# A change to a kernel

A Trainium2 kernel in raw Bass for eight cores. Each change is traced through the code before it is run; then its result is given, and at the end why.

## The inputs

The reference program's inputs, by name, type and shape, before any split over the cores:

~~~text
L0_attn_a_x: float32 [8, 512, 128]
L0_attn_a_qkv_w: float32 [384, 128]
L0_attn_a_qkv_b: float32 [384]
L0_attn_a_proj_w: float32 [128, 128]
L0_attn_a_proj_b: float32 [128]
L0_attn_b_Wq: float32 [16, 128, 64]
L0_attn_b_Wk: float32 [16, 128, 64]
L0_attn_b_Wv: float32 [16, 128, 64]
L0_attn_b_Wo: float32 [16, 64, 128]
L0_attn_b_bq: float32 [16, 64]
L0_attn_b_bk: float32 [16, 64]
L0_attn_b_bv: float32 [16, 64]
L0_attn_b_bo: float32 [128]
L0_ffn_ln_gamma: float32 [128]
L0_ffn_ln_beta: float32 [128]
L0_ffn_fc1_q: int32 [128, 512]
L0_ffn_fc1_scales: float32 [1, 512]
L0_ffn_fc1_bias: float32 [512]
L0_ffn_fc2_q: int32 [512, 128]
L0_ffn_fc2_scales: float32 [4, 128]
L0_ffn_fc2_bias: float32 [128]
~~~

## The kernel

This version passes the check below. Parts that the changes do not touch are left out, as marked.

~~~python
from contextlib import ExitStack
import numpy as np
import concourse.bass as bass
from concourse import mybir
F32 = mybir.dt.float32
F32R = mybir.dt.float32r
BF16 = mybir.dt.bfloat16
I32 = mybir.dt.int32
ALU = mybir.AluOpType
ACT = mybir.ActivationFunctionType
AX = mybir.AxisListType
CORES = 8
P = 128
D = 128
B, N = 8, 512
TT = N // P
EPS = 1e-5
HA, DA = 16, 8
HL = HA // CORES
NG = 4
GP = 4
# ... lines 22 to 29 stand in the diff
FT = FF // P
FU = 2
NU = N // FU
TU = TT // FU
SCALE_A = float(DA) ** -0.5
# ... lines 35 to 41 stand in the diff
def columns(widths, name):
    names = list(widths)
    start = sum(widths[n] for n in names[:names.index(name)])
    return slice(start, start + widths[name])
def wait(eng, sem, v):
    if v > 0:
        eng.wait_ge(sem, v)
# ... lines 49 to 71 left out
        sem = lambda n: ctx.enter_context(nc.semaphore(f"f_{n}"))
# ... lines 73 to 102 left out
def program(nc, d, out):
    with ExitStack() as ctx:
        sb = lambda n, s, t: ctx.enter_context(nc.sbuf_tensor(n, s, t))
        sem = lambda n: ctx.enter_context(nc.semaphore(n))
        BANKS = ctx.enter_context(nc.psum_tensor("bank", [P, 8, N], F32))
        bank = [BANKS[:, k, :] for k in range(8)]
        C1 = sb("first_consts", [P, sum(FIRST.values())], F32)
        C2 = sb("later_consts", [P, sum(LATER.values())], F32)
        CW = sb("wide_consts", [P, sum(WIDE.values())], F32)
        first = lambda n: C1[:, columns(FIRST, n)]
        later = lambda n: C2[:, columns(LATER, n)]
        wide = lambda n: CW[:, columns(WIDE, n)]
# ... lines 115 to 117 left out
        WO = sb("b_wo", [P, NP, P], F32)
# ... lines 119 to 129 left out
        WL = sb("b_wqk_lo", [P, NP, 2, P], F32R)
        BVW = sb("b_bv_wide", [P, NP, P], F32)
        BOV = sb("b_bo_total", [P, P], F32)
# ... lines 133 to 136 left out
        X = sb("x_own", [P, TT, P], F32)
# ... lines 138 to 150 left out
        NMW = [sb(f"a_neg_max{r}", [P, TT, P], F32) for r in R]
        PR = [sb(f"a_probs{kt}", [P, GP, N], F32) for kt in range(TT)]
# ... lines 153 to 160 left out
        Q2 = [sb(f"b_q2_{r}", [P, 2, N], F32R) for r in R]
        K2 = [sb(f"b_k2_{r}", [P, 2, N], F32R) for r in R]
# ... lines 163 to 170 left out
        XN = [XN0[:], PR[3][:, 0:2, :].rearrange("p b (t d) -> p b t d", t=TT)]
        XT = [XT0[:], PR[3][:, 2:4, :]]
        ROT = [ROT0[:], PR[2][:, 0, :]]
        LESS = [LESS0[:], PR[2][:, 1, :]]
# ... lines 175 to 185 stand in the diff
        P0, P1, P2, DS = PR[0][:, 0:2, :], PR[0][:, 2:4, 0:N - P], PR[1][:, 0:2, :], PR[1][:, 2:4, 0:N - P]
# ... lines 187 to 197 stand in the diff
        first_in = sem("first_in")
        tables_in = sem("tables_in")
# ... lines 200 to 203 left out
        arrived = [sem(f"xa_in{k}") for k in range(NG + 1)]
# ... lines 205 to 214 left out
        bias_total = sem("bias_total")
# ... lines 216 to 230 left out
        xt_copied = sem("a_xt_copied")
        qk_done = sem("a_qk_done")
        v_done = sem("a_v_done")
        rot_done = sem("a_rot_done")
        v_ready = sem("a_v_ready")
        vt_copied = sem("a_vt_copied")
        v_turned = sem("a_v_turned")
        hi_done = sem("a_hi_done")
        lo_done = sem("a_lo_done")
        sel_copied = sem("a_sel_copied")
# ... lines 241 to 249 stand in the diff
        max_added = sem("a_max_added")
        s_filled = sem("a_s_filled")
        exp_done = sem("a_exp_done")
# ... lines 253 to 256 left out
        o_done = sem("a_o_done")
        oc_turned = sem("a_oc_turned")
        oc_copied = sem("a_oc_copied")
# ... lines 260 to 276 left out
        rd_copied = [sem(f"b_rd_copied{r}") for r in R]
# ... lines 278 to 282 left out
        pairs = [(bank[7], bank[6]), (bank[0], bank[1])]
        RD_STEP = 16 * 2 * TT
# ... lines 285 to 307 stand in the diff
            return (bS if i == 0 else bM)[:, qk, :]
        def spread_bank(i):
            return bM[:, 0, :] if i == NP - 2 else bT
        @block.sync
        def _(sp):
            def load_batches(b, n):
# ... lines 314 to 328 stand in the diff
                wait(sp, z_done, i - 1)
                for h in R:
# ... lines 331 to 336 left out
            sp.dma_start(C1[:, 0:split], d["first"][:, 0:split]).then_inc(first_in, 16)
            load_batches(1, 1)
            sp.dma_start(C1[:, split:], d["first"][:, split:]).then_inc(tables_in, 16)
            load_batches(2, 2)
            load_batches(4, 2)
            sp.dma_start(CW[:], d["wide"].partition_broadcast(P)).then_inc(wide_in, 16)
            load_batches(6, 2)
            sp.dma_start(X[:], d["x_own"].rearrange("(t p) d -> p t d", p=P)).then_inc(x_in, 16)
            sp.dma_start(C2[:], d["later"]).then_inc(later_in, 16)
            sp.dma_start(Q1W[:], d["fc1_q"]).then_inc(ffn_w_in, 16)
            sp.dma_start(Q2W[:], d["fc2_q"].rearrange("(f p) n -> p f n", p=P)).then_inc(ffn_w_in, 16)
# ... lines 348 to 355 stand in the diff
                    sp.dma_start(TRI[h * DB:(h + 1) * DB, half], TRIANGLE[half * DB:(half + 1) * DB]).then_inc(halves_in, 16)
            for i in range(NP - 2):
                spread_recip(i)
            for c in range(FU):
                sp.wait_ge(F.x_new, F.count(1, c))
                sp.dma_start(out.rearrange("(t p) d -> p t d", p=P)[:, tiles_of(c), :], X[:, tiles_of(c), :])\
                    .then_inc(stored, 16)
            sp.wait_ge(stored, 16 * FU)
        @block.gpsimd
        def _(pool):
            def root(b):
                if b < B - LATE_BATCHES:
                    pool.wait_ge(a_var_done, b + 1)
                else:
                    late = b - (B - LATE_BATCHES)
                    pool.wait_ge(a_square_by_act, TT * (late + 1))
                    nc.gpsimd.tensor_scalar(a_ve[:, b], a_ve[:, b], 1.0 / D, EPS, ALU.mult, ALU.add).then_inc(a_var_by_pool, 1)
                    pool.wait_ge(a_var_by_pool, late + 1)
                nc.gpsimd.tensor_tensor(a_rstd[:, b], a_ve[:, b], MINUS_HALF[:, 0:TT], ALU.pow).then_inc(a_rstd_done, 1)
            def norm(u, batches=range(BPG)):
# ... lines 376 to 380 left out
                pool.wait_ge(a_rstd_done, BPG * (u + 1))
                for bl in batches:
                    b = u * BPG + bl
                    if u > 1:
                        pool.wait_ge(xt_turned, BEFORE[u] * BPG + bl + 1)
                    for t in range(TT):
# ... lines 387 to 396 stand in the diff
                for _ in w.shape[2:]:
                    zero = zero.unsqueeze(2)
                zero = zero.broadcast_to(list(w.shape))
                nc.gpsimd.tensor_tensor(hi, w, zero, ALU.add).then_inc(w_step, 1)
# ... lines 401 to 403 left out
            def ffn_weights():
                pool.wait_ge(ffn_w_in, 32)
                pool.wait_ge(wide_in, 16)
                nc.gpsimd.tensor_scalar(W1[:], Q1W[:], -128.0, None, ALU.add).then_inc(w_step, 1)
                nc.gpsimd.tensor_scalar(W2[:], Q2W[:], -128.0, None, ALU.add).then_inc(w_step, 1)
                nc.gpsimd.tensor_scalar(B2H[:], wide("b2"), 0.5, None, ALU.mult).then_inc(ffn_ready, 1)
                split.steps += 2
                pool.wait_ge(w_step, split.steps)
                nc.gpsimd.tensor_tensor(W1[:], W1[:], wide("fc1_s"), ALU.mult).then_inc(w_step, 1)
# ... lines 413 to 415 left out
                pool.wait_ge(w_step, split.steps)
# ... lines 417 to 420 left out
            def query_weights_hi(j):
                zero = ZERO[:].unsqueeze(2).unsqueeze(3).broadcast_to([P, 2, 2, P])
                nc.gpsimd.tensor_tensor(WH[:, j:j + 2], WQK[:, j:j + 2], zero, ALU.add).then_inc(w_step, 1)
# ... lines 424 to 430 stand in the diff
                pool.wait_ge(later_in, 16)
                for j in range(NP):
                    last = nc.gpsimd.tensor_copy(BVW[:, j, :], later("bv")[:, j:j + 1].broadcast_to([P, P]))
# ... lines 434 to 473 left out
            def bias_out(layer, c):
                pool.wait_ge(F.xn3_ready, F.count(layer, c))
                pool.wait_ge(bias_total, 1)
                nc.gpsimd.tensor_tensor(X[:, tiles_of(c), :], X[:, tiles_of(c), :],
                                        BOV[:].unsqueeze(1).broadcast_to([P, TU, P]), ALU.add).then_inc(F.x_biased, 1)
# ... lines 479 to 485 left out
            def den_first(i):
                pool.wait_ge(probs_masked, 2 * i + 1)
                wait(pool, den_done, i)
                nc.gpsimd.tensor_tensor(DS, P0[:, :, P:N], P1, ALU.add).then_inc(den_step, 1)
            def den_rest(i):
                pool.wait_ge(probs_masked, 2 * i + 2)
                for k in range(2):
                    pool.wait_ge(den_step, 3 * i + k + 1)
                    cols = slice(P + k * P, N - P)
                    nc.gpsimd.tensor_tensor(DS[:, :, cols], DS[:, :, cols], P2[:, :, k * 3 * P:k * 2 * P + 2 * P],
                                            ALU.add).then_inc(den_step, 1)
            nc.gpsimd.memset(MINUS_HALF[:], -0.5).then_inc(pool_set, 1)
# ... lines 498 to 504 stand in the diff
            for g in range(NG):
                nc.gpsimd.memset(VS[g][:, :, :, DA:DA + 1], 1.0).then_inc(v_set, 1)
            pool.wait_ge(pool_set, 2)
# ... lines 508 to 514 stand in the diff
            root(2 * BPG)
            root(2 * BPG + 1)
            norm(2)
# ... lines 518 to 524 stand in the diff
            for j in range(0, NP, 2):
# ... lines 526 to 550 left out
        def _(pe):
            def turn_x(u, bl):
                if (b := u * BPG + bl) < POOL_FROM:
# ... lines 554 to 568 stand in the diff
                        last = nc.tensor.matmul(pQK[u][k:k + 32, :], first("wqk")[:, rot * 32:(rot + 1) * 32],
                                                XT[SET[u]][:, bl, :], start=True, stop=True)
                last.then_inc(qk_done, 1)
            def project_v(u):
# ... lines 573 to 584 stand in the diff
                last.then_inc(v_turned, 1)
            def select(u, qk):
# ... lines 587 to 610 stand in the diff
                    nc.tensor.matmul(to[:, 0:2 * P], SEL[:, 0:P], SEL[:], start=True, stop=True)
# ... lines 612 to 646 stand in the diff
                                            start=(kt == 0), stop=(kt == TT - 1), skip_group_check=True)
                last.then_inc(pv_done, 1)
# ... lines 649 to 656 stand in the diff
                    last = nc.tensor.matmul(pX[m:m + 32, k * 36:(k + 1) * 36], tokens, first("sel_out"),
                                            start=True, stop=True)
# ... lines 659 to 664 stand in the diff
                    for m in range(TT):
                        rows = slice(m * ROWS, (m + 1) * ROWS)
                        last = nc.tensor.matmul(pX[rows, at:at + ROWS], ON[rows, p, :], IDENT[rows, rows],
                                                start=True, stop=True)
                last.then_inc(oc_turned, 1)
            def project_out(c):
                a, _ = F.banks[c]
# ... lines 672 to 678 stand in the diff
                    t = c + k * FU
# ... lines 680 to 682 left out
            def turn_h(layer, c):
                _, b = F.banks[c]
                pe.wait_ge(F.h_ready, F.count(layer, c))
                if layer == 0:
                    pe.wait_ge(max_reduced, UNITS)
# ... lines 688 to 713 left out
            def turn_xt(layer, c):
                _, b = F.banks[c]
# ... lines 716 to 719 left out
            def values(layer, c, k):
# ... lines 721 to 724 left out
                for half in range(2):
                    to = v_banks[c][k][half][:]
                    w = slice(half * N, (half + 1) * N)
                    if k > 0:
                        pe.wait_ge(F.v_copied, F.count(layer, c, 2 * TU, 2 * k + half - 1))
                    nc.tensor.matmul(to, XTH[:, xt], WVH[:, w], start=True, stop=False)
                    nc.tensor.matmul(to, XTH[:, xt], WVL[:, w], start=False, stop=False)
                    if half == 0:
                        pe.wait_ge(F.xt_lo, F.count(layer, c))
                    nc.tensor.matmul(to, XTL[:, xt], WVH[:, w], start=False, stop=True).then_inc(F.v_mm, 1)
            def sum_bias(j):
# ... lines 736 to 742 stand in the diff
                if i == 1:
                    pe.wait_ge(F.xt_lo, F.count(0, 1))
                elif i > 1:
# ... lines 746 to 825 left out
            def denominators(i):
                wait(pe, recip_done, i)
# ... lines 828 to 849 left out
            warm_up(2)
# ... lines 851 to 867 stand in the diff
                if (u := unit_at(k, "turn_x0")) is not None:
                    turn_x(u, 0)
                if (u := unit_at(k, "turn_x1")) is not None:
# ... lines 871 to 873 left out
                for qk in range(2):
                    if (u := unit_at(k, ("select_q", "select_k")[qk])) is not None:
                        select(u, qk)
                if (u := unit_at(k, "project_v")) is not None:
# ... lines 878 to 914 stand in the diff
                fc1_lo(0, 1, part)
            turn_xt(0, 0)
            fc2(0, 1)
            values(0, 0, 0)
# ... lines 919 to 977 left out
        def _(act):
            def copy_xt(u, bl):
                act.wait_ge(xt_turned, u * BPG + bl + 1)
                wait(act, qk_done, BEFORE[u] + 1)
                wait(act, v_done, BEFORE[u] + 1)
                nc.scalar.activation(XT[SET[u]][:, bl, :], pT[u][bl][:], ACT.Copy).then_inc(xt_copied, 1)
            def mean_late(n):
                b, t = B - LATE_BATCHES + n // TT, n % TT
                act.wait_ge(xa_in[b], 16)
                wait(act, a_mean_by_act, n - 3)
                nc.scalar.activation(OT[:, n % 4 * P:(n % 4 + 1) * P], XA[:, b, t, :], ACT.Copy, scale=-1.0 / D,
                                     accum_out=a_neg_mean[:, b, t:t + 1]).then_inc(a_mean_by_act, 1)
            def square_late(n):
                b, t = B - LATE_BATCHES + n // TT, n % TT
                act.wait_ge(a_mean_by_act, n + 1)
                wait(act, a_square_by_act, n - 3)
                nc.scalar.activation(OCT[:, n % 4 * P:(n % 4 + 1) * P], XA[:, b, t, :], ACT.Square, bias=a_neg_mean[:, b, t:t + 1],
                                     accum_out=a_ve[:, b, t:t + 1]).then_inc(a_square_by_act, 1)
            def copy_vt(u):
                act.wait_ge(v_done, u + 1)
                wait(act, v_turned, u)
                nc.scalar.activation(VT[:], pV[u][0:BPG * 32, :], ACT.Identity, bias=first("bv")[0:BPG * 32])\
                    .then_inc(vt_copied, 1)
            def high(u):
                act.wait_ge(rot_done, u + 1)
                wait(act, sel_done, 2 * (BEFORE[u] + 1))
                nc.scalar.activation(PARTS[SET[u]][0], ROT[SET[u]], ACT.Copy).then_inc(hi_done, 1)
            def less(u, qk):
                act.wait_ge(sel_done, 2 * u + qk + 1)
                wait(act, stacked, 2 * u if qk == 0 else 2 * u + 1)
# ... lines 1008 to 1023 stand in the diff
                nc.scalar.activation(OT[:], pO[:], ACT.Copy).then_inc(ot_copied, 1)
            def copy_rows(g):
                act.wait_ge(oc_turned, g + 1)
                w = BPG * ROWS
                dst = OCT[:].rearrange("p (h n) -> p h n", h=HL)[:, :, g * w:(g + 1) * w]
                nc.scalar.activation(dst, pX[:, 0:HL * w].rearrange("p (h n) -> p h n", h=HL), ACT.Copy)\
                    .then_inc(oc_copied, 1)
            def copy_ht(layer, c):
                _, b = F.banks[c]
# ... lines 1033 to 1036 left out
                nc.scalar.activation(F.HTH[c][:], b[:, 0:NU], ACT.Identity, scale=g, bias=s).then_inc(F.ht_copied, 1)
                nc.scalar.activation(F.HT[c][:], b[:, 0:NU], ACT.Identity, scale=g, bias=s).then_inc(F.ht_copied, 1)
# ... lines 1039 to 1046 left out
            def turn_hi(layer, c):
                _, b = F.banks[c]
# ... lines 1049 to 1056 left out
            def high_b(i, qk):
                dst, bias = ((QH, "bq"), (KH, "bk"))[qk]
# ... lines 1059 to 1062 left out
            def max_rows(i):
                act.wait_ge(nm_turned, i + 1)
                wait(act, st_filled, 3 * (i - 1))
                nc.scalar.activation(MX[i % 2], bT, ACT.Copy).then_inc(max_in, 1)
            def exp_b(i, part):
                act.wait_ge(st_filled, 3 * i + part + 1)
                if part == 0:
                    wait(act, b_pv, 4 * i)
                    wait(act, den_done, i)
                to, src = ((P0, bS), (P1, bL[:, :, 0:N - P]), (P2, bS))[part]
                nc.scalar.activation(to, src, ACT.Exp, scale=SCALE_B).then_inc(b_exp, 1)
            def copy_z(i):
                act.wait_ge(b_pv, TT * (i + 1))
                wait(act, wo_done, i - 1)
                nc.scalar.activation(Z[i % 2], bZ[:], ACT.Copy).then_inc(z_copied, 1)
# ... lines 1078 to 1083 left out
            start = columns(FIRST, "sel_q").start
            nc.scalar.activation(SEL[:], C1[:, start:start + 2 * P], ACT.Copy).then_inc(sel_copied, 1)
            high(0)
# ... lines 1087 to 1097 stand in the diff
                    exp_unit(k)
                if 0 <= (n := k - LAST_STATISTICS) < LATE_BATCHES * TT:
# ... lines 1100 to 1106 left out
                if (u := unit_at(k, "rotate")) is not None:
                    high(u)
                if (u := unit_at(k, "project_v")) is not None:
                    copy_vt(u)
# ... lines 1111 to 1125 stand in the diff
            for t in range(FT):
                silu(0, 1, t)
            turn_hi(0, 0)
            load_table(ACT.Exp)
# ... lines 1130 to 1132 left out
            act.wait_ge(s_filled, UNITS)
# ... lines 1134 to 1159 left out
        def _(dve):
# ... lines 1161 to 1174 left out
            def norm_a(b, tiles=range(TT)):
                u, bl = divmod(b, BPG)
# ... lines 1177 to 1182 left out
            def rotate(u):
                dve.wait_ge(qk_done, u + 1)
                wait(dve, hi_done, BEFORE[u] + 1)
                nc.vector.scalar_tensor_tensor(ROT[SET[u]], pQK[u][:], first("bqk"), first("rot"), ALU.add, ALU.mult)\
                    .then_inc(rot_done, 1)
# ... lines 1188 to 1192 left out
            def values_a(u):
                dve.wait_ge(v_turned, u + 1)
                dve.wait_ge(v_set, 2 * NG)
                src = pV[u][:, 0:TT * BPG * 32].rearrange("p (t b c) -> p t b c", t=TT, b=BPG)[:, :, :, 0:HL * DA]
                for bl in range(BPG):
                    last = nc.vector.tensor_copy(VS[u][:, :, bl * HL:(bl + 1) * HL, 0:DA],
                                                 src[:, :, bl].rearrange("p t (h d) -> p t h d", h=HL))
                last.then_inc(v_ready, 1)
            def stack(u, qk):
# ... lines 1202 to 1213 stand in the diff
                nc.vector.tensor_tensor(QS[g][:], pX[:], QS[g][:].bitcast(F32), ALU.add).then_inc(max_added, 1)
            def finish(g):
                dve.wait_ge(o_turned, 2 * g + 2)
                o = pX[:, 0:4 * 36].rearrange("p (k c) -> p k c", k=4)
                nc.vector.reciprocal(RDA[:], o[:, :, 32:36]).then_inc(o_recip, 1)
                dve.wait_ge(o_recip, g + 1)
                wait(dve, oc_turned, g)
                nc.vector.tensor_tensor(ON[:].rearrange("r h (k d) -> r k h d", d=DA),
                                        o[:, :, 0:32].rearrange("p k (h d) -> p k h d", h=GP),
                                        RDA[:].unsqueeze(3).broadcast_to([P, 4, GP, DA]), ALU.mult).then_inc(o_done, 1)
            def x_middle(c):
                a, _ = F.banks[c]
                dve.wait_ge(F.projected, F.count(0, c))
                dve.wait_ge(x_biased, 1)
                nc.vector.tensor_tensor(X[:, tiles_of(c), :], a[:, 0:NU].rearrange("p (t n) -> p t n", t=TU),
                                        X[:, tiles_of(c), :], ALU.add).then_inc(F.x_mid, 1)
# ... lines 1230 to 1266 left out
            def x_final(layer, c):
                dve.wait_ge(F.fc2_done, F.count(layer, c))
                dve.wait_ge(F.xr_ready, F.count(layer, c))
                nc.vector.scalar_tensor_tensor(X[:, tiles_of(c), :], F.out_banks[c][:, 0:NU].rearrange("p (t n) -> p t n", t=TU),
                                               0.5, F.XR[c][:], ALU.mult, ALU.add).then_inc(F.x_new, 1)
# ... lines 1272 to 1274 left out
            def turn_lo(layer, c):
                _, b = F.banks[c]
                dve.wait_ge(F.xt_hi, F.count(layer, c))
                cut = lambda tensor: tensor[:].rearrange("p (t n) -> p t n", t=TT)[:, tiles_of(c), :]
                nc.vector.tensor_tensor(cut(XTL), b[:, 0:NU].rearrange("p (t n) -> p t n", t=TU),
                                        cut(XTH).bitcast(F32), ALU.subtract).then_inc(F.xt_lo, 1)
# ... lines 1281 to 1289 stand in the diff
                    nc.vector.memset(ONE[h * DB:h * DB + 1].bitcast(F32), 1.0).then_inc(ones_set, 1)
            def low_b(i, qk):
                dst, hi, bias = ((QL, QH, "bq"), (KL, KH, "bk"))[qk]
                dve.wait_ge(b_hi, 2 * i + qk + 1)
                nc.vector.scalar_tensor_tensor(dst[i % 3], projected_b(i, qk), later(bias)[:, i:i + 1],
                                               hi[i % 3].bitcast(F32), ALU.add, ALU.subtract).then_inc(b_lo, 1)
            def reduce_b(i, part):
                dve.wait_ge(sm_filled, 3 * i + part + 1)
                if part == 0:
                    wait(dve, nm_turned, i - 1)
# ... lines 1300 to 1308 left out
            def recip_den(i):
                r = i % 2
                dve.wait_ge(den_done, i + 1)
                wait(dve, rd_copied[r], RD_STEP * (i // 2))
# ... lines 1313 to 1360 left out
            for k in range(-AHEAD, LAST_STEP):
# ... lines 1362 to 1365 left out
                if (u := unit_at(k, "values")) is not None:
                    values_a(u)
                if (u := unit_at(k - 1, "rotate")) is not None:
                    low(u)
# ... lines 1370 to 1389 stand in the diff
            unit_statistics(1, F.stats, F.stats_done)
            statistics(0, 1)
# ... lines 1392 to 1442 left out
def shape_constants():
    half = DA // 2
# ... lines 1445 to 1450 left out
    assert sin.shape[0] == 2 * half
    rot = np.concatenate([np.tile(cos, (2 * HL * BPG, 1)), np.tile(sin, (2 * HL * BPG, 1))], 0).astype(np.float32)
    sel = np.zeros((2, P, P), np.float32)
# ... lines 1454 to 1459 stand in the diff
        for dim in range(DA):
            for qk in range(2):
                for turned in range(2):
                    row = turned * 64 + bl * 32 + qk * HL * DA + hl * DA + dim
                    for term in range(3):
                        sel[qk, row, 32 * p + 1 + term * DA + dim] = 1.0
            mask[0, 32 * p + 1 + DA + dim] = -1.0
# ... lines 1467 to 1473 stand in the diff
    shared = {
        "x_all": c(i["L0_attn_a_x"]),
# ... lines 1476 to 1495 left out
    for core in range(CORES):
# ... lines 1497 to 1499 left out
        wqk = np.stack([w_own, w_own[:, :, turned]]).reshape(2 * 2 * HL * DA, D).T
        bqk = np.stack([np.broadcast_to(x.reshape(-1), (BPG, 2 * HL * DA)) for x in (b_own, b_own[:, :, turned])])
        wv = np.concatenate([w[2, own].reshape(HL * DA, D).T, np.zeros((D, 32 - HL * DA), np.float32)], 1)
        bv = np.zeros((P // 32, 32), np.float32)
        bv[:, 0:HL * DA] = b[2, own].reshape(-1)
        parts = tables | {"wqk": wqk, "wv": wv, "bqk": bqk.reshape(P, 1), "bv": bv.reshape(P, 1)}
        rows = {"bp": i["L0_attn_a_proj_b"], "b2": i["L0_ffn_fc2_bias"],
# ... lines 1507 to 1526 left out
~~~

## The check

Each version is built for the chip and then run in the instruction-level simulator with its race detector on. The run must end, and the outputs must be finite and agree with the reference within bounds. A version can fail by a data race, a semaphore race, a deadlock, NaN or inf, wrong values, a read of memory that it has not written, or a refusal by the build. The simulator fills memory that was never written with NaN and refuses most reads of bytes that still belong to an earlier tile.

## Change 1, to the kernel above

~~~diff
--- before.py
+++ after.py
@@ -22,8 +22,10 @@
 BPG = GP // HL
 ROWS = N // (P // DA)
 TOK = P // DA
-UNITS = NG * GP * TT
-AHEAD = 20
+HALF = GP // 2
+PER = HALF * TT
+UNITS = NG * PER
+AHEAD = 10
 HB, DB = 16, 64
 NP = HB // 2
 FF = 512
@@ -35,7 +37,7 @@
 SCALE_B = float(DB) ** -0.5
 MASKED = -1e30
 R = range(2)
-FIRST = {"wqk": 64, "wv": 32, "bqk": 1, "bv": 1, "mask_q": 1, "mask_k": 1, "ones_k": 1, "sel_out": 36,
+FIRST = {"wqk": 64, "wv": 32, "bqk": 1, "bv": 1, "mask_q": 1, "mask_k": 1, "ones_k": 1, "half": HALF, "sel_out": 36,
          "ident": P, "sel_q": P, "sel_k": P, "rot": N}
 LATER = {"wp": P, "gb": 2, "b1": FT, "bq": NP, "bk": NP, "bv": NP}
 WIDE = {"bp": P, "b2": P, "bo": P, "fc1_s": FF, "fc2_s": FT * P}
@@ -175,11 +177,8 @@
         PARTS = [(PARTS0[:, 0, :], PARTS0[:, 1, :]), (XTH[:], XTL[:])]
         QS = [Q1[g // 2][:, g % 2, :] for g in range(NG)]
         KS = [K1[g // 2][:, g % 2, :] for g in range(NG)]
-        KP = [[Q2[p // 2][:, p % 2, :] for p in range(GP)],
-              [K2[p // 2][:, p % 2, :] for p in range(GP)],
-              [WL[:, 2 * p:2 * p + 2].rearrange("p j q n -> p (j q n)") for p in range(GP)]]
-        KP.append(KP[0])
         slot = [t[r][:, k, :] for t in (Q1, K1, Q2, K2) for r in R for k in range(2)]
+        KP = [slot[8 + 2 * n:10 + 2 * n] for n in (2, 3, 1, 0)]
         QH, QL, KH, KL = (slot[3 * k:3 * k + 3] for k in range(4))
         MX = slot[12:14]
         ONE = slot[14][:, 0:P]
@@ -187,11 +186,13 @@
         Z = [PR[2][:, r, :] for r in R]
         RD = [PR[2][:, 2 + r, :] for r in R]
         VB = XA[:].rearrange("p b t d -> p (b t d)").rearrange("p (t e) -> p t e", t=TT)
-        pM, pS, pO, pX = [bank[0], bank[1], bank[6]], bank[2:4], bank[4], bank[5]
-        pT = [bank[2:4], bank[2:4], [bank[7], bank[7]], [bank[7], bank[7]]]
-        pQK = [bank[4], bank[2], bank[7], bank[7]]
-        pV = [bank[4], bank[4], bank[7], bank[7]]
-        pSel = [(bank[7], bank[5]), (bank[3], bank[2]), (bank[7], bank[7]), (bank[7], bank[7])]
+        pO, pX = bank[4], bank[5]
+        max_slots = [BANKS[:, 0:2, :], BANKS[:, 6:8, :]]
+        score_slots = [BANKS[:, 2:4, :], BANKS[:, 0:2, :]]
+        pT = [bank[2:4], bank[2:4], bank[2:4], [pX, pX]]
+        pQK = [bank[4], bank[2], bank[4], pX]
+        pV = [bank[4], bank[4], pX, pX]
+        pSel = [(bank[7], bank[5]), (bank[3], bank[2]), (pX, pX), (pX, pX)]
         SET = [0, 1, 0, 0]
         BEFORE = [-1, -1, 0, 2]
         bM, bS, bL, bO, bZ, bT, bD = BANKS[:, 0:2, :], BANKS[:, 2:4, :], BANKS[:, 6:8, :], bank[4], bank[5], bank[6], bank[7]
@@ -241,9 +242,7 @@
         sel_done = sem("a_sel_done")
         less_done = sem("a_less_done")
         stacked = sem("a_stacked")
-        pairs_set = sem("a_pairs_set")
-        pairs_in = sem("a_pairs_in")
-        pair_copied = sem("a_pair_copied")
+        padded = sem("a_padded")
         max_filled = sem("a_max_filled")
         max_reduced = sem("a_max_reduced")
         max_turned = sem("a_max_turned")
@@ -285,23 +284,46 @@
         F = FeedForward(nc, ctx, RAW, pairs, (bank[4], bank[2]))
         v_banks = [[pairs[0], pairs[0]], [(bZ, bO), (bZ, bO)]]
         block = ctx.enter_context(nc.Block())
-        STEPS = {'turn_x0': {2: -10, 3: 8}, 'turn_x1': {2: -7, 3: 11}, 'project': {1: -18, 2: -5, 3: 13}, 'rotate': {1: -18, 2: -5, 3: 12}, 'project_v': {0: -18, 1: -13, 2: -2, 3: 14}, 'turn_v': {0: -15, 1: -9, 2: -2, 3: 15}, 'values': {0: -15, 1: -9, 2: -2, 3: 14}, 'select_q': {1: -14, 2: 0, 3: 17}, 'select_k': {1: -12, 2: 4, 3: 20}}
-        LAST_STATISTICS = -AHEAD + 2
+        STEPS = {
+            "turn_x0": {2: -4, 3: 5}, "turn_x1": {2: -3, 3: 6},
+            "project": {1: -9, 2: -2, 3: 8},
+            "rotate": {1: -9, 2: -2, 3: 8},
+            "project_v": {0: -10, 1: -8, 2: 0, 3: 13},
+            "turn_v": {0: -9, 1: -6, 2: 1, 3: 14},
+            "values": {0: -9, 1: -6, 2: 1, 3: 14},
+            "select_q": {1: -7, 2: 2, 3: 9}, "select_k": {1: -6, 2: 3, 3: 11},
+        }
+        TURN = -1
+        PAD = 1
+        OUT = 10
+        ROWS_TURN = 12
+        LAST_STATISTICS = -AHEAD + 1
         LATE_BATCHES = 3
-        LAST_STEP = UNITS + 9
+        LAST_STEP = UNITS + 6
         POOL_FROM = 3
-        BIAS = {UNITS + 3: range(0, 3), UNITS + 5: range(3, NP)}
-        FILL = {UNITS + 7: 6}
-        FFN_STEP = 41
+        BIAS = {UNITS + 1: range(0, 3), UNITS + 3: range(3, NP)}
+        FILL = {UNITS + 4: 6}
+        FFN_STEP = 24
         def unit_at(k, stage):
             return next((u for u, step in STEPS[stage].items() if step == k), None)
         def at_step(k, offset):
-            g, rest = divmod(k - offset, GP * TT)
+            g, rest = divmod(k - offset, PER)
             return g if rest == 0 and 0 <= g < NG else None
-        def after_group(k, steps):
-            return at_step(k, (20 if k >= UNITS else 22) + steps)
-        def score_bank(n):
-            return pS[n % 2] if n < UNITS - GP * TT else (*pS, *pM[0:2])[n % 4]
+        def score_slot(n):
+            return score_slots[0] if n < UNITS - AHEAD else score_slots[n % 2]
+        def turning_freed(k):
+            uses = [(-AHEAD - 1, stacked, 2)]
+            uses += [(g * PER + TURN, max_added, g + 1) for g in range(NG)]
+            uses += [(g * PER + OUT, o_done, g + 1) for g in range(NG)]
+            uses += [(g * PER + ROWS_TURN, oc_copied, g + 1) for g in range(NG)]
+            for u in range(2, NG):
+                uses += [(STEPS["project_v"][u], vt_copied, u + 1), (STEPS["turn_v"][u], v_ready, u + 1),
+                         (STEPS["select_q"][u], stacked, 2 * u + 1), (STEPS["select_k"][u], stacked, 2 * u + 2)]
+            u = NG - 1
+            uses += [(STEPS["turn_x0"][u], xt_copied, BPG * u + 1), (STEPS["turn_x1"][u], xt_copied, BPG * u + 2),
+                     (STEPS["project"][u], rot_done, u + 1)]
+            assert len({step for step, *_ in uses}) == len(uses)
+            return max((use for use in uses if use[0] < k), key=lambda use: use[0])[1:]
         def max_banks(i, part):
             return (bL, bS, bL)[part] if i == 0 else bM
         def projected_b(i, qk):
@@ -314,15 +336,6 @@
                 src = d["x_all"][b:b + n].rearrange("b (p t) d -> p b (t d)", t=TT)
                 dst = XA[:, b:b + n].rearrange("p b t d -> p b (t d)")
                 sp.dma_start(dst, src).then_inc(xa_in[b], 16)
-            def copy_pairs(g):
-                sp.wait_ge(stacked, 2 * g + 2)
-                if g < 3:
-                    sp.wait_ge(pairs_set, g + 1)
-                else:
-                    sp.wait_ge(s_filled, GP * TT)
-                for p in range(GP):
-                    rows = slice(32 * p, 32 * p + 32)
-                    sp.dma_start(KP[g][p][rows].bitcast(F32), KS[g][rows].bitcast(F32)).then_inc(pairs_in, 16)
             def spread_recip(i):
                 r = i % 2
                 sp.wait_ge(recip_done, i + 1)
@@ -348,8 +361,6 @@
             sp.dma_start(WV[:], d["wv_b"]).then_inc(b_w_in, 16)
             sp.dma_start(WO[:], d["wo"].rearrange("(j r) n -> r j n", r=P)).then_inc(b_w_in, 16)
             sp.dma_start(WQK[:], d["wqk_b"]).then_inc(b_w_in, 16)
-            for g in range(1, NG):
-                copy_pairs(g)
             sp.wait_ge(masks_set, 6)
             for half in R:
                 for h in R:
@@ -387,10 +398,6 @@
                         last = nc.gpsimd.tensor_scalar(XN[SET[u]][:, bl, t, :], XA[:, b, t, :], a_neg_mean[:, b, t:t + 1],
                                                        a_rstd[:, b, t:t + 1], ALU.add, ALU.mult)
                     last.then_inc(xn_by_pool, 1)
-            def pairs_zero(g):
-                for p in range(GP):
-                    last = nc.gpsimd.memset(KP[g][p].bitcast(F32), 0.0)
-                last.then_inc(pairs_set, 1)
             def split(w, hi, lo, done):
                 n = split.steps = split.steps + 1
                 zero = ZERO[:]
@@ -424,7 +431,6 @@
             def query_weights_lo(j):
                 split.steps += 1
                 pool.wait_ge(w_step, split.steps)
-                pool.wait_ge(s_filled, 3 * GP * TT)
                 nc.gpsimd.tensor_tensor(WL[:, j:j + 2], WQK[:, j:j + 2], WH[:, j:j + 2].bitcast(F32), ALU.subtract)\
                     .then_inc(wqk_ready, 1)
             def spread_bias():
@@ -498,7 +504,6 @@
             nc.gpsimd.memset(ZERO[:], 0.0).then_inc(pool_set, 1)
             for r in R:
                 nc.gpsimd.memset(NMW[r][:], 0.0).then_inc(nm_set, 1)
-            pairs_zero(0)
             for g in range(NG):
                 nc.gpsimd.memset(VS[g][:], 0.0).then_inc(v_set, 1)
             pool.wait_ge(v_set, NG)
@@ -508,7 +513,6 @@
             for b in range(BPG):
                 root(b)
             pool.wait_ge(xn_ready, BPG)
-            pairs_zero(1)
             for b in range(BPG, 2 * BPG):
                 root(b)
             norm(1, range(1, BPG))
@@ -518,7 +522,6 @@
             bias_x()
             for b in range(3 * BPG, B):
                 root(b)
-            pairs_zero(2)
             norm(3)
             ffn_weights()
             value_weights()
@@ -554,15 +557,21 @@
                     pe.wait_ge(xn_ready, b + 1)
                 else:
                     pe.wait_ge(xn_by_pool, b - POOL_FROM + 1)
-                if u == 1 or u > 1 and bl == 1:
-                    pe.wait_ge(xt_copied, bl + 1 if u == 1 else u * BPG + 1)
-                elif u > 1:
-                    pe.wait_ge(stacked, 2 * u if u == 3 else 1)
+                if u == 1:
+                    pe.wait_ge(xt_copied, bl + 1)
+                elif u == 2:
+                    pe.wait_ge(stacked, 4)
+                elif u == 3:
+                    pe.wait_ge(*turning_freed(STEPS[("turn_x0", "turn_x1")[bl]][u]))
                 for t in range(TT):
                     last = nc.tensor.transpose(pT[u][bl][:, t * P:(t + 1) * P], XN[SET[u]][:, bl, t, :], IDENT)
                 last.then_inc(xt_turned, 1)
             def project(u):
                 pe.wait_ge(xt_copied, BPG * (u + 1))
+                if u == 2:
+                    pe.wait_ge(v_ready, 2)
+                elif u == 3:
+                    pe.wait_ge(*turning_freed(STEPS["project"][u]))
                 for rot in range(2):
                     for bl in range(BPG):
                         k = (rot * BPG + bl) * 32
@@ -573,12 +582,16 @@
                 pe.wait_ge(rot_done, u + 1)
                 if u == 1:
                     pe.wait_ge(v_ready, 1)
+                elif u > 1:
+                    pe.wait_ge(*turning_freed(STEPS["project_v"][u]))
                 for bl in range(BPG):
                     last = nc.tensor.matmul(pV[u][32 * bl:32 * bl + 32, :], first("wv"), XT[SET[u]][:, bl, :],
                                             start=True, stop=True)
                 last.then_inc(v_done, 1)
             def turn_v(u):
                 pe.wait_ge(vt_copied, u + 1)
+                if u > 1:
+                    pe.wait_ge(*turning_freed(STEPS["turn_v"][u]))
                 w = BPG * 32
                 for t in range(TT):
                     last = nc.tensor.transpose(pV[u][:, t * w:(t + 1) * w], VT[:, t * P:(t + 1) * P], IDENT[0:w, 0:w])
@@ -587,24 +600,22 @@
                 pe.wait_ge(hi_done, u + 1)
                 pe.wait_ge(lo_done, u + 1)
                 pe.wait_ge(sel_copied, 1)
-                if u > 1 and qk == 0:
-                    pe.wait_ge(v_ready, u + 1)
-                elif u > 1:
-                    pe.wait_ge(stacked, 2 * u + 1)
+                if u > 1:
+                    pe.wait_ge(*turning_freed(STEPS[("select_q", "select_k")[qk]][u]))
                 rows = SEL[:, qk * P:(qk + 1) * P]
                 for part in range(2):
                     last = nc.tensor.matmul(pSel[u][qk][:], rows, PARTS[SET[u]][part],
                                             start=(part == 0), stop=(part == 1))
                 last.then_inc(sel_done, 1)
             def max_unit(n):
-                g, p, qt = n // (GP * TT), n // TT % GP, n % TT
-                wait(pe, max_reduced, n - 2)
+                g, a, qt = n // PER, n // TT % HALF, n % TT
+                wait(pe, max_reduced, n - 1)
+                pe.wait_ge(padded, HALF * g + a + 1)
                 tokens = slice(qt * P, (qt + 1) * P)
-                if g == 0:
-                    pe.wait_ge(pair_copied, p + 1)
-                else:
-                    pe.wait_ge(pairs_in, 16 * GP * g)
-                nc.tensor.matmul(pM[n % 3][:], QS[g][:, tokens], KP[g][p], start=True, stop=True).then_inc(max_filled, 1)
+                for h in R:
+                    rows = slice(h * 2 * 32, (h + 1) * 2 * 32)
+                    last = nc.tensor.matmul(max_slots[n % 2][:, h, :], QS[g][rows, tokens], KP[g][a][rows], start=True, stop=True)
+                last.then_inc(max_filled, 1)
             def keep_busy(n, to):
                 pe.wait_ge(sel_copied, 1)
                 for _ in range(n):
@@ -612,35 +623,34 @@
             def warm_up(n):
                 pe.wait_ge(nm_set, 2)
                 for _ in range(n):
-                    nc.tensor.matmul(pM[2][:, 0:P], NMW[0][:, 0, :], NMW[0][:, 0, :], start=True, stop=True)
+                    nc.tensor.matmul(bank[6][:, 0:P], NMW[0][:, 0, :], NMW[0][:, 0, :], start=True, stop=True)
             def turn_max(g):
-                pe.wait_ge(max_reduced, (g + 1) * GP * TT)
-                wait(pe, max_added, g)
-                wait(pe, oc_copied, g - 1)
+                pe.wait_ge(max_reduced, (g + 1) * PER)
+                pe.wait_ge(*turning_freed(g * PER + TURN))
                 for qt in range(TT):
                     last = nc.tensor.transpose(pX[:, qt * P:(qt + 1) * P], NMW[g % 2][:, qt, :], IDENT)
                 last.then_inc(max_turned, 1)
             def score_unit(n):
-                g, kt, p = n // (GP * TT), n // GP % TT, n % GP
+                g, kt, a = n // PER, n // HALF % TT, n % HALF
                 pe.wait_ge(max_added, g + 1)
-                if n < 2:
-                    pe.wait_ge(stacked, 4)
-                if n < UNITS - GP * TT + 2:
-                    wait(pe, exp_done, n - 1)
-                elif n < UNITS - GP * TT + 4:
+                if n == 0:
+                    pe.wait_ge(xt_copied, 3 * BPG)
+                if n <= UNITS - AHEAD:
+                    wait(pe, exp_done, n)
+                elif n == UNITS - AHEAD + 1:
                     pe.wait_ge(max_reduced, UNITS)
                 else:
-                    pe.wait_ge(exp_done, n - 3)
-                if g == 0:
-                    pe.wait_ge(pair_copied, GP)
-                else:
-                    pe.wait_ge(pairs_in, 16 * GP * g)
-                nc.tensor.matmul(score_bank(n)[:], KP[g][p][:, kt * P:(kt + 1) * P], QS[g], start=True, stop=True)\
-                    .then_inc(s_filled, 1)
+                    pe.wait_ge(exp_done, n - 1)
+                for h in R:
+                    rows = slice(h * 2 * 32, (h + 1) * 2 * 32)
+                    last = nc.tensor.matmul(score_slot(n)[:, h, :], KP[g][a][rows, kt * P:(kt + 1) * P], QS[g][rows],
+                                            start=True, stop=True)
+                last.then_inc(s_filled, 1)
             def pv(g, kt):
-                pe.wait_ge(exp_done, (g * TT + kt + 1) * GP)
+                pe.wait_ge(exp_done, (g * TT + kt + 1) * HALF)
                 if kt == 0:
                     pe.wait_ge(v_ready, max(g + 1, 2))
+                    pe.wait_ge(rot_done, max(g + 1, 3))
                     wait(pe, ot_copied, g)
                 for p in range(GP):
                     last = nc.tensor.matmul(pO[32 * p:32 * p + 32, :], VS[g][:, kt, p, :], PR[kt][:, p, :],
@@ -649,8 +659,7 @@
             def turn_out(g, half):
                 if half == 0:
                     pe.wait_ge(ot_copied, g + 1)
-                    pe.wait_ge(max_added, min(g + 2, NG))
-                    wait(pe, oc_copied, g)
+                    pe.wait_ge(*turning_freed(g * PER + OUT))
                 for j in range(half * TOK // 2, (half + 1) * TOK // 2):
                     m, k = 32 * (j % 4), j // 4
                     tokens = OT[:, j % TT * P + k:(j % TT + 1) * P:TOK // TT]
@@ -659,6 +668,7 @@
                 last.then_inc(o_turned, 1)
             def turn_rows(g):
                 pe.wait_ge(o_done, g + 1)
+                pe.wait_ge(*turning_freed(g * PER + ROWS_TURN))
                 for p in range(GP):
                     bl, hl = divmod(p, HL)
                     at = (hl * BPG + bl) * ROWS
@@ -672,7 +682,7 @@
                 pe.wait_ge(oc_copied, NG // FU * (c + 1))
                 pe.wait_ge(later_in, 16)
                 if c == 0:
-                    pe.wait_ge(stacked, 2 * NG)
+                    pe.wait_ge(max_reduced, UNITS)
                 else:
                     pe.wait_ge(exp_done, UNITS)
                 for k in range(TU):
@@ -736,7 +746,7 @@
                 pe.wait_ge(bias_wide, 1)
                 pe.wait_ge(b_w_in, 48)
                 pe.wait_ge(exp_done, UNITS)
-                nc.tensor.matmul(pS[1][:, 0:P], BVW[:, j, :], WO[:, j, :], start=(j == 0), stop=(j == NP - 1))\
+                nc.tensor.matmul(bank[3][:, 0:P], BVW[:, j, :], WO[:, j, :], start=(j == 0), stop=(j == NP - 1))\
                     .then_inc(bias_sum, 1)
             def project_b(i, qk):
                 pe.wait_ge(wqk_ready, i // 2 + 1)
@@ -851,17 +861,17 @@
             turn_x(0, 1)
             warm_up(3)
             project(0)
-            keep_busy(20, pM[2])
+            keep_busy(20, bank[6])
             select(0, 0)
             select(0, 1)
             turn_x(1, 0)
-            keep_busy(6, pM[2])
+            keep_busy(6, bank[6])
             turn_x(1, 1)
-            keep_busy(10, pM[2])
+            keep_busy(10, bank[6])
             for k in range(-AHEAD, LAST_STEP):
                 if k + AHEAD < UNITS:
                     max_unit(k + AHEAD)
-                if k < -4:
+                if k < -2:
                     keep_busy(2, pX)
                 if 0 <= k < UNITS:
                     score_unit(k)
@@ -878,37 +888,37 @@
                     project_v(u)
                 if (u := unit_at(k, "turn_v")) is not None:
                     turn_v(u)
-                if (g := at_step(k, -3)) is not None:
+                if (g := at_step(k, TURN)) is not None:
                     turn_max(g)
                 for kt in range(TT):
-                    if (g := at_step(k, 6 + 4 * kt)) is not None:
+                    if (g := at_step(k, 2 + HALF * kt)) is not None:
                         pv(g, kt)
-                if (g := after_group(k, 0)) is not None:
+                if (g := at_step(k, OUT)) is not None:
                     for half in range(2):
                         turn_out(g, half)
-                if (g := after_group(k, 3)) is not None:
+                if (g := at_step(k, ROWS_TURN)) is not None:
                     turn_rows(g)
                 if k in BIAS:
                     for j in BIAS[k]:
                         sum_bias(j)
                 if k in FILL:
-                    keep_busy(FILL[k], pS[0])
-                if k == FFN_STEP + 2:
+                    keep_busy(FILL[k], bank[2])
+                if k == FFN_STEP:
                     project_out(0)
-                if k == FFN_STEP + 10:
+                if k == FFN_STEP + 4:
                     turn_h(0, 0)
-                if k == FFN_STEP + 14:
+                if k == FFN_STEP + 6:
                     fc1_hi(0, 0, 0)
                     fc1_lo(0, 0, 0)
-                if k == FFN_STEP + 16:
+                if k == FFN_STEP + 7:
                     fc1_hi(0, 0, 1)
                     fc1_lo(0, 0, 1)
             fc2(0, 0, range(0, 2))
             project_out(1)
             fc2(0, 0, range(2, FT))
-            keep_busy(8, pS[0])
+            keep_busy(8, bank[2])
             turn_h(0, 1)
-            keep_busy(8, pS[0])
+            keep_busy(8, bank[2])
             for part in range(2):
                 fc1_hi(0, 1, part)
             for part in range(2):
@@ -1008,16 +1018,15 @@
                 bias = first("ones_k") if qk else 0.0
                 nc.scalar.activation(LESS[SET[u]].bitcast(F32R), pSel[u][qk][:], ACT.Identity,
                                      scale=first(("mask_q", "mask_k")[qk]), bias=bias).then_inc(less_done, 1)
-            def copy_pair(p):
-                act.wait_ge(stacked, 2)
-                act.wait_ge(pairs_set, 1)
-                rows = slice(32 * p, 32 * p + 32)
-                nc.scalar.activation(KP[0][p][rows], KS[0][rows].bitcast(F32), ACT.Copy).then_inc(pair_copied, 1)
+            def pad(g, a):
+                act.wait_ge(stacked, 2 * g + 2)
+                nc.scalar.activation(KP[g][a], KS[g].bitcast(F32), ACT.Identity, scale=first("half")[:, a:a + 1], bias=0.0)\
+                    .then_inc(padded, 1)
             def exp_unit(n):
-                g, kt, p = n // (GP * TT), n // GP % TT, n % GP
+                g, kt, a = n // PER, n // HALF % TT, n % HALF
                 act.wait_ge(s_filled, n + 1)
                 wait(act, pv_done, (g - 1) * TT + kt + 1)
-                nc.scalar.activation(PR[kt][:, p, :], score_bank(n)[:], ACT.Exp, scale=SCALE_A).then_inc(exp_done, 1)
+                nc.scalar.activation(PR[kt][:, a:a + HALF + 1:HALF, :], score_slot(n), ACT.Exp, scale=SCALE_A).then_inc(exp_done, 1)
             def copy_out(g):
                 act.wait_ge(pv_done, (g + 1) * TT)
                 wait(act, o_turned, 2 * g)
@@ -1087,11 +1096,9 @@
             less(0, 0)
             less(0, 1)
             copy_xt(1, 0)
-            copy_pair(0)
-            copy_pair(1)
+            for a in range(HALF):
+                pad(0, a)
             copy_xt(1, 1)
-            copy_pair(2)
-            copy_pair(3)
             load_table(ACT.Exp)
             for k in range(-AHEAD, LAST_STEP):
                 if 0 <= k < UNITS:
@@ -1111,15 +1118,18 @@
                 for qk in range(2):
                     if (u := unit_at(k, ("select_q", "select_k")[qk])) is not None:
                         less(u, qk)
-                if (g := at_step(k, 18)) is not None:
+                if (u := unit_at(k - PAD, "select_k")) is not None:
+                    for a in range(HALF):
+                        pad(u, a)
+                if (g := at_step(k, PER)) is not None:
                     copy_out(g)
-                if (g := after_group(k, 4)) is not None:
+                if (g := at_step(k, ROWS_TURN)) is not None:
                     copy_rows(g)
-                if k == FFN_STEP + 11:
+                if k == FFN_STEP + 4:
                     copy_ht(0, 0)
-                if k == UNITS:
+                if k == UNITS - 1:
                     load_table(ACT.Silu)
-                if k == UNITS + 3:
+                if k == UNITS + 1:
                     for t in range(FT):
                         silu(0, 0, t)
             copy_ht(0, 1)
@@ -1202,12 +1212,12 @@
                 dve.wait_ge(less_done, 2 * u + qk + 1)
                 nc.vector.tensor_tensor((QS, KS)[qk][u][:], pSel[u][qk][:], LESS[SET[u]], ALU.add).then_inc(stacked, 1)
             def reduce_unit(n):
-                g, p, qt = n // (GP * TT), n // TT % GP, n % TT
+                g, a, qt = n // PER, n // TT % HALF, n % TT
                 dve.wait_ge(max_filled, n + 1)
-                if p == 0 and qt == 0:
+                if a == 0 and qt == 0:
                     wait(dve, max_turned, g - 1)
                     dve.wait_ge(nm_set, 2)
-                nc.vector.tensor_reduce(NMW[g % 2][:, qt, 32 * p:32 * p + 1], pM[n % 3][:], AX.X, ALU.max, negate=True)\
+                nc.vector.tensor_reduce(NMW[g % 2][:, qt, 32 * a:P:32 * HALF], max_slots[n % 2], AX.X, ALU.max, negate=True)\
                     .then_inc(max_reduced, 1)
             def add_max(g):
                 dve.wait_ge(max_turned, g + 1)
@@ -1281,9 +1291,9 @@
             def total_bias():
                 dve.wait_ge(bias_sum, NP)
                 dve.wait_ge(wide_in, 16)
-                nc.vector.tensor_tensor(BOV[:], pS[1][:, 0:P], wide("bo"), ALU.add).then_inc(bias_total, 1)
+                nc.vector.tensor_tensor(BOV[:], bank[3][:, 0:P], wide("bo"), ALU.add).then_inc(bias_total, 1)
             def set_ones():
-                dve.wait_ge(s_filled, 2 * GP * TT)
+                dve.wait_ge(s_filled, 2 * PER)
                 nc.vector.memset(ONE.bitcast(F32), 0.0).then_inc(ones_set, 1)
                 dve.wait_ge(ones_set, 1)
                 for h in R:
@@ -1370,20 +1380,20 @@
                 for qk in range(2):
                     if (u := unit_at(k - 1, ("select_q", "select_k")[qk])) is not None:
                         stack(u, qk)
-                if (g := at_step(k, -3)) is not None:
+                if (g := at_step(k, TURN)) is not None:
                     add_max(g)
-                if (g := after_group(k, 1)) is not None:
+                if (g := at_step(k, OUT)) is not None:
                     finish(g)
-                if k == FFN_STEP + 3:
+                if k == FFN_STEP:
                     x_middle(0)
                     unit_statistics(0, F.stats, F.stats_done)
                     statistics(0, 0)
-                if k == FFN_STEP + 8:
+                if k == FFN_STEP + 3:
                     norm_h(0, 0)
                     norm_x(0, 0)
-                if k == FFN_STEP + 12:
+                if k == FFN_STEP + 5:
                     split_h(0, 0)
-                if k == FFN_STEP + 14:
+                if k == FFN_STEP + 6:
                     set_ones()
             total_bias()
             x_middle(1)
@@ -1454,6 +1464,7 @@
     mask = np.zeros((2, P, 1), np.float32)
     ones = np.zeros((P, 1), np.float32)
     out = np.zeros((P, GP * DA + GP), np.float32)
+    half_mask = np.stack([np.arange(P) // 32 % HALF == a for a in range(HALF)], 1).astype(np.float32)
     for p in range(GP):
         bl, hl = divmod(p, HL)
         ones[32 * p] = 1.0
@@ -1467,7 +1478,7 @@
             mask[1, 32 * p + 1 + 2 * DA + dim] = -1.0
             out[32 * p + dim, p * DA + dim] = 1.0
         out[32 * p + DA, GP * DA + p] = 1.0
-    return {"rot": rot, "sel_q": sel[0], "sel_k": sel[1], "mask_q": mask[0], "mask_k": mask[1], "ones_k": ones,
+    return {"rot": rot, "sel_q": sel[0], "sel_k": sel[1], "mask_q": mask[0], "mask_k": mask[1], "ones_k": ones, "half": half_mask,
             "sel_out": out, "ident": np.eye(P, dtype=np.float32)}
 def lay_out(i):
     c = np.ascontiguousarray
~~~

### Trace

1. The diff, in order.
- Constants: HALF=2, PER=8, UNITS=32, AHEAD=10. `FIRST` gains two columns, `half`.
- KP becomes pairs of slots. Banks: max slots (0,1) and (6,7); score slots (2,3) and late (0,1). pT, pQK, pV and pSel are remapped, with pX=bank 5.
- `padded` replaces pairs_set, pairs_in and pair_copied. STEPS is rescheduled and `turning_freed` is new.
- SP loses copy_pairs; Pool loses pairs_zero and one s_filled wait.
- PE: waits in turn_x, project, project_v, turn_v, select and the turns. Max and score become two K=64 matmuls each.
- ACT: pad, a two-bank exp, new steps. DVE: a two-bank reduce, new steps. Host: the `half` table.

2. Slots. `slot` lists Q1 0-3, K1 4-7, Q2 8-11, K2 12-15. `slot[8 + 2 * n:10 + 2 * n]` for n=2,3,1,0 gives KP[0]=12,13, KP[1]=14,15, KP[2]=10,11, KP[3]=8,9. QS is 0-3 and KS 4-7, so all are disjoint. ONE is slot 14, a KP[1] slot. `dve.wait_ge(s_filled, 2 * PER)` waits for 16, past the last group 1 score.

3. Values. `half` column a is 1 where row//32 % 2 == a. For a=1, h=0 (rows 0-63), only pair 1 survives; for h=1, only pair 3. The reduce writes `32 * a:P:32 * HALF`, columns 32 and 96, matching pairs 1 and 3. The exp writes `a:a + HALF + 1:HALF`, planes 1 and 3; for a=0 planes 0 and 2. The ones row 32p survives in its own pad. The other pair's rows are finite times zero. The mapping holds.

4. Operands. Input [P,2,512] reduced over X gives [P,2]. `exp_b` already reads two banks in one activation. `less` already uses an Identity with pointer scale and 0.0 bias. Every byte of KP is written by pad, so dropping the memsets leaves nothing unwritten. Does padding precede reading? Max units wait `padded, HALF * g + a + 1`, and score units of that group follow on PE. The pad waits `stacked, 2 * g + 2`. C1 grows by 8 bytes per partition.

5. Row tiles. The Trainium skill, on PSUM, warns that different row tiles must not write one bank at once. h=0 and h=1 write different banks of a slot (0/1, 6/7, 2/3), and each bank always gets the same h. This risk does not arise here.

6. Max slots. Unit n waits max_reduced n-1, so unit n-2 has been reduced: unit 2 waits 1, unit 31 waits 30. Unit 1 writes bank 7, which was pSel[0][0]; padded 1 implies stacked 2, so stack(0,0) has read it.

7. Score slots. Unit 1 waits exp_done 1 and unit 22 waits 22, all on banks 2,3. Unit 23 takes banks 0,1 after max_reduced 32. Unit 24 takes 2,3 and waits exp_done 23, covering unit 22. Unit 31 waits 30, covering 29. Before unit 0, banks 2,3 held pT[2]; xt_copied 6 covers both copies. turn_x(2) waited for stacked 4, which covers pSel[1].

8. Bank 4. project_v(1) waits v_ready 1; project(2) waits v_ready 2; pv(0,0) waits rot_done 3, after rotate(2). The next pv group waits ot_copied.

9. Bank 5 uses in step order: -1 turn_max, 0 project_v, 1 turn_v, 2 and 3 select, 5 and 6 turn_x(3), 7 turn_max, 8 project(3), 9 select_q, 10 out, 11 select_k, 12 rows, 13 project_v, 14 turn_v, 15 turn_max, 18, 20, 23, 26, 28, 34, 36. Together with the -11 seed they are distinct, so the assert holds. Each waits for its predecessor's last reader: step 11 waits o_done 1; step 12 waits stacked 8; step 15 waits v_ready 4. Does keep_busy break this? It writes pX only for k=-10..-3, after max_unit(0) has waited for padded 1 and hence stack(0,1). Its next reader follows turn_max at -1. That closes it.

10. Overlays. ROT[1] and LESS[1] lie in PR[2], XN[1] and XT[1] in PR[3]. exp_unit(4) first touches PR[2]. Unit 0's score already depends on stacked 4, and ACT waited v_done 2 in copy_vt(1). All set-1 readers are finished.

11. Deadlock at startup. PE at -10 needs padded 1; ACT pads before its loop, on stacked 2, from select(0,*) before PE's loop. Group 1 max starts at k=-2 and its pad is at -5. project_v(0) is at -10, turn_v(0) at -9, values(0) at -9, project_v(1) at -8: no backward wait.

12. Late statistics. root(5) needs four squares, and means run from ACT step -9 to -6 for that batch. norm(2) must finish before turn_x(2,0) at -4. The square_late call is among omitted lines; a lag of one or two steps would still fit if it stands before copy_xt(2,0). For unit 3, the last mean is at step 2 and turn_x at 5.

13. Middle and end. At k=12, PE issues max_unit(22) and score_unit(12), then turn_rows(0). It needs stacked 8, from DVE at 12, which needs less(3,1) at ACT step 11. ACT's pads at 12 need only that stack; copy_rows follows. Group 3 max begins at k=14 on padded 7. Group 2 begins at k=6 with pad at 4. turn_max(3) at 23 needs max_reduced 32, reached by DVE at step 21. pv(0,3) at k=8 needs exp_done 8; copy_out(0) at ACT step 8 follows exp_unit(8), whose score is issued earlier in PE's step 8. No cycle appears.

14. Reads of OT and OCT. Means write OT until step 2, copy_out(0) at 8 behind pv_done 4, which follows exp_done 8, later on ACT than the means. turn_out waits ot_copied. ON is guarded by oc_turned g.

15. FFN start. project_out(0) at 24 writes bank 7 after max_reduced 32 and oc_copied 2 (rows at 20). project_out(1) writes bank 0 after exp_done 32. DVE norm_h is at 27, PE turn_h at 28, ACT copy_ht at 28. The Silu table is loaded at 31, after exp_unit(31) in the same step. sum_bias at 33 waits exp_done 32 before bank 3; FILL at 36 touches bank 2 later.

16. Removed waits. WL no longer holds pairs, so query_weights_lo needs no s_filled. SP's copy_pairs waits vanish before the TRI DMAs; TRI's storage is in omitted lines, and the DMA still waits masks_set 6. b-phase slots 8-11 are KP[2] and KP[3]; ACT's `act.wait_ge(s_filled, UNITS)` precedes them.

17. Weighing. No printed line yields a fault. The riskiest new access is the shared bank 5, closed by `turning_freed` naming the last reader of each previous use; next is score_unit(0) on banks 2,3, closed by `xt_copied, 3 * BPG`. Remaining doubt lies in omitted lines around statistics and TRI. The forecast is a pass.

Verdict before the run: it passes the check (chance of passing: 82 in 100).

### Result

The version passed the check.

## Why change 1 passed

A near version deadlocked:

~~~text
DeadlockException: Deadlock detected!
simulate(): machine quiescent with 17 timeline(s) still parked — deadlock:
  Core 0: DVE waits for PE, PE waits for DVE.
  Core 0: DVE is stuck at I-2900 (TensorReduce, kernel.py:1220): a_max_filled (Sem150) is 3 and must be >= 4. PE I-528 (Matmult, kernel.py:617) would add 1, but comes 4 instructions after I-523, where PE is stuck; 28 more instructions would add to it.
  Core 0: PE is stuck at I-523 (Matmult, kernel.py:588): a_v_ready (Sem140) is 0 and must be >= 1. DVE I-2904 (TensorCopy, kernel.py:1208) would add 1, but comes 3 instructions after I-2900, where DVE is stuck; 3 more instructions would add to it.
[cut]
~~~

From that version to this one:

~~~diff
--- before.py
+++ after.py
@@ -289,7 +289,7 @@
             "project": {1: -9, 2: -2, 3: 8},
             "rotate": {1: -9, 2: -2, 3: 8},
-            "project_v": {0: -9, 1: -8, 2: 0, 3: 13},
-            "turn_v": {0: -7, 1: -6, 2: 1, 3: 14},
-            "values": {0: -7, 1: -6, 2: 1, 3: 14},
+            "project_v": {0: -10, 1: -8, 2: 0, 3: 13},
+            "turn_v": {0: -9, 1: -6, 2: 1, 3: 14},
+            "values": {0: -9, 1: -6, 2: 1, 3: 14},
             "select_q": {1: -7, 2: 2, 3: 9}, "select_k": {1: -6, 2: 3, 3: 11},
         }
@@ -1124,5 +1124,5 @@
                 if (g := at_step(k, PER)) is not None:
                     copy_out(g)
-                if (g := at_step(k, ROWS_TURN + 1)) is not None:
+                if (g := at_step(k, ROWS_TURN)) is not None:
                     copy_rows(g)
                 if k == FFN_STEP + 4:
~~~

The easiest place to break is bank 4 at start-up. `pV[0]` and `pV[1]` are both `bank[4]`, so `project_v(1)` waits `pe.wait_ge(v_ready, 1)`. That count comes from `values_a(0)`, which needs `turn_v(0)`. Each engine runs its stream in order, so no producer may stand behind an instruction that waits, even indirectly, for `project_v(1)`. Here `"values": {0: -9, ...}` and `"turn_v": {0: -9, ...}` precede `project_v(1)` at -8.

In the near version both stood at -7. PE issued max units 0 to 2 at steps -10 to -8, then stopped in `project_v(1)`: I-523, `a_v_ready` 0. DVE reached `reduce_unit(3)` at -7, I-2900, with `a_max_filled` at 3 and 4 needed. `max_unit(3)` stands behind I-523, and the `v_ready` increment (I-2904) behind I-2900: the cycle in the message. The rule comes from the code's waits and the message.

The second hunk removes another cycle, not run because the first came earlier. At step 13 `project_v(3)` waits, through `turning_freed`, for `oc_copied` 1. ACT at 13 places `copy_vt(3)`, waiting `v_done` 4, before a `copy_rows(0)` at `ROWS_TURN + 1`. With `at_step(k, ROWS_TURN)` the copy is issued at 12.

On a chip. No chip run of this version is shown, and a pass in the simulator leaves that open.

The trace in hindsight. The forecast was right. Step 11 decided it by listing -10, -9, -9 and -8, with step 8 naming the bank 4 waits; it did not write out the `v_ready` cycle with `reduce_unit`. Step 13 checked `copy_rows` at 12 but not against `copy_vt(3)` at 13.

Step 12 is false in "norm(2) must finish before turn_x(2,0) at -4": batch 4 waits `xn_by_pool` 4 - 3 + 1 = 2, while both batches of `norm(2)` bring it to 3. Only the first batch is needed, though `norm(2)` begins after `a_rstd_done` 6.

Steps 12, 14 and 16 rested partly on left-out lines: the calls for late means and squares, and TRI's storage. The pass settles these for the simulator.

To carry over. When a change moves stages in a table of steps that several in-order engines share, check for each bank reuse that the last reader's whole chain is issued on every engine before any instruction that waits, even indirectly, for the reusing matmul, including the order inside one step.
